# A change to a kernel

A Trainium2 kernel in raw Bass. Each change is traced through the code before it is run; then its result is given, and at the end why.

## The inputs

From the reference program:

~~~python
kernel_name = 'mk_prb_d1_jaxref_r4_9bbe10'
~~~

The reference program's inputs, by name, type and shape:

~~~text
L0_attn_x: float32 [2, 2048, 512]
L0_attn_Wq: float32 [512, 512]
L0_attn_bq: float32 [512]
L0_attn_Wk: float32 [512, 64]
L0_attn_bk: float32 [64]
L0_attn_Wv: float32 [512, 64]
L0_attn_bv: float32 [64]
L0_attn_Wo: float32 [512, 512]
L0_attn_bo: float32 [512]
L0_ffn_gate_w: float32 [512, 8]
L0_ffn_w_gate: float32 [8, 512, 352]
L0_ffn_w_up: float32 [8, 512, 352]
L0_ffn_w_down: float32 [8, 352, 512]
L0_ffn_sw_gate: float32 [512, 704]
L0_ffn_sw_up: float32 [512, 704]
L0_ffn_sw_down: float32 [704, 512]
~~~

## The kernel

This version passes the check below. Parts that the changes do not touch are left out, as marked.

~~~python
from contextlib import ExitStack
import concourse.bass as bass
from concourse import mybir
from concourse.alu_op_type import AluOpType as ALU
ACT = mybir.ActivationFunctionType
AX = mybir.AxisListType
F32 = mybir.dt.float32
F32R = mybir.dt.float32r
BF16 = mybir.dt.bfloat16
I32 = mybir.dt.int32
P = 128
MASKED = -3.0e38
EPS = 1e-5
def layer_kernel(nc, x, Wq, bq, Wk, bk, Wv, bv, Wo, bo, gate_w, w_gate, w_up, w_down,
                 sw_gate, sw_up, sw_down, out):
    B, T, D = x.shape
    E, _, H = w_gate.shape
    HS = sw_gate.shape[1]
    KV = Wk.shape[1]
    DH = 32
    NKV = KV // DH
    TILES = B * T // P
    DK = D // P
    HC = -(-H // P)
# ... lines 25 to 27 left out
    SLOT_TILES = 2 * B * T // P + E
    HG = P // DH
    GROUPS = D // P
    QB = 512
    NQB = T // QB
    KT = T // P
    SCALE = float(DH) ** -0.5
    KROWS = 3 * DH
    QROWS = KROWS + 2
# ... lines 37 to 40 left out
    def dram(name, shape, dt=F32):
        return nc.dram_tensor(name, shape, dt, kind="Internal").ap()
# ... lines 43 to 46 left out
    slot_d = dram("slot_token_scratch", (SLOT_TILES * P, 1), I32)
# ... lines 48 to 55 left out
    def wait(eng, sem, value):
        if not isinstance(value, int) or value > 0:
            eng.wait_ge(sem, value)
    def wait_apart(eng, sem, value, passed):
        if not isinstance(value, int) or value > 0:
            eng.wait_ge(sem, value)
            eng.sem_inc(passed, 1)
    outer = ExitStack()
    with outer:
        def keep(name, shape, dt=F32):
            return outer.enter_context(nc.sbuf_tensor(name, shape, dt))
        ident = keep("ident", [P, P])
        ident16 = keep("ident16", [P, P], BF16)
        below16 = keep("masked_above_diagonal", [P, P], BF16)
        above16 = keep("masked_below_diagonal", [P, P], BF16)
# ... lines 71 to 76 stand in the diff
            def sb(name, shape, dt=F32):
                return ctx.enter_context(nc.sbuf_tensor(name, shape, dt))
            def pb(name, shape, dt=F32):
                return ctx.enter_context(nc.psum_tensor(name, shape, dt))
            def sem(name):
                return ctx.enter_context(nc.semaphore(name))
            raw_in = sb("raw_in", [P, DK, C_END])
            raw_gu = sb("raw_gu", [P, DK, 2 * HS])
            raw_dn = sb("raw_dn", [P, SC, D])
            in_h, in_l = sb("in_h", [P, DK, C_END], F32R), sb("in_l", [P, DK, C_END], F32R)
            gu_h, gu_l = sb("gu_h", [P, DK, 2 * HS], F32R), sb("gu_l", [P, DK, 2 * HS], F32R)
# ... lines 88 to 95 left out
            seed = sb("seed", [P, 1], I32)
            newton = sb("newton", [P, 3, 3])
            xn = sb("xn", [P, D])
            xT_h, xT_l = sb("xT_h", [P, DK, P], F32R), sb("xT_l", [P, DK, P], F32R)
            q_sb = sb("q_sb", [P, D])
# ... lines 101 to 109 stand in the diff
            p_x = pb("p_x", [P, DK, P])
            p_q = pb("p_q", [P, D])
# ... lines 112 to 114 left out
            p_g, p_u = p_gu[:, 0:2, 0:HS // 2], p_gu[:, 2:4, 0:HS // 2]
# ... lines 116 to 121 left out
            x_loaded, xr_loaded, xr_ready = sem("x_loaded"), sem("xr_loaded"), sem("xr_ready")
            ln_step, xn_done = sem("ln_step"), sem("xn_done")
# ... lines 124 to 137 stand in the diff
                    body(t)
                body(TILES - 2)
# ... lines 140 to 209 left out
            def _(act):
                act.wait_ge(w_loaded[0], 64)
                act.activation(in_h[:], raw_in[:], ACT.Copy).then_inc(w_hi, 1)
                def xT_hi(t):
                    act.wait_ge(xT_done, t + 1)
                    wait(act, qkv_done, t)
                    wait(act, gu_done, t)
                    act.activation(xT_h[:], p_x[:], ACT.Copy).then_inc(xTh_done, 1)
                xT_hi(0)
                act.wait_ge(w_loaded[1], 32)
                act.activation(gu_h[:], raw_gu[:], ACT.Copy).then_inc(w_hi, 1)
                act.wait_ge(w_loaded[2], 32)
                act.activation(dn_h[:, 0:SC - 1, :], raw_dn[:, 0:SC - 1, :], ACT.Copy).then_inc(w_hi, 1)
                act.activation(dn_h[0:S_REST, SC - 1, :], raw_dn[0:S_REST, SC - 1, :], ACT.Copy).then_inc(w_hi, 1)
                def body(t):
                    before, here, after = has(t)
                    if before:
                        act.wait_ge(hT_done, t)
                        act.activation(hT_h[:], p_hT[:, 0:SC, :], ACT.Copy).then_inc(hTh_done, 1)
# ... lines 229 to 236 stand in the diff
                    if after:
                        xT_hi(t + 1)
                steps(act, body)
            @block.vector
            def _(dve):
                def normalise(t):
                    base = LN_STEPS * t
                    n = 0
                    def done(ins):
                        nonlocal n
                        n += 1
                        ins.then_inc(ln_step, 1)
                        dve.wait_ge(ln_step, base + n)
                    dve.wait_ge(x_loaded, 16 * (t + 1))
                    done(dve.bn_stats(stats[:], xs[:]))
                    dve.sem_inc(passed, 1)
                    done(dve.bn_aggr(mean_var[:], stats[:]))
                    done(dve.tensor_scalar_add(ve[:], mean_var[:, 1:2], EPS))
                    done(dve.tensor_scalar(seed[:], ve[:].bitcast(I32), 1, None, ALU.logical_shift_right))
                    done(dve.tensor_scalar(seed[:], seed[:], -1.0, float(0x5F3759DF), ALU.mult, ALU.add))
                    y = seed[:].bitcast(F32)
                    for i in range(3):
                        done(dve.scalar_tensor_tensor(out=newton[:, i, 0:1], in0=y, scalar=y, in1=ve[:],
                                                      op0=ALU.mult, op1=ALU.mult))
                        done(dve.tensor_scalar(newton[:, i, 1:2], newton[:, i, 0:1], -0.5, 1.5, ALU.mult, ALU.add))
                        done(dve.tensor_tensor(newton[:, i, 2:3], newton[:, i, 1:2], y, ALU.mult))
                        y = newton[:, i, 2:3]
                    assert n == LN_STEPS
                    wait(dve, xT_done, t)
                    wait(dve, xn_stored, 16 * t)
                    dve.tensor_scalar(xn[:], xs[:], mean_var[:, 0:1], y, ALU.subtract, ALU.mult).then_inc(xn_done, 1)
# ... lines 268 to 283 left out
                def body(t):
# ... lines 285 to 288 left out
                    if here:
                        dve.wait_ge(qkv_done, t + 1)
                        wait(dve, kT_done, t)
                        dve.tensor_tensor(k_raw[:], p_kv[:, 0:KV].rearrange("p (g d) -> p g d", g=NKV),
                                          bias[:, C_KV:C_KV + KV].rearrange("p (g d) -> p g d", g=NKV),
                                          ALU.add).then_inc(k_split, 1)
                        dve.tensor_tensor(v_all[:, bass.ds(t, 1), :], p_kv[:, KV:2 * KV].unsqueeze(1),
                                          bias[:, C_KV + KV:C_GATE].unsqueeze(1), ALU.add)
                        dve.tensor_copy(logits[:, bass.ds(t, 1), :], p_kv[:, 2 * KV:2 * KV + E].unsqueeze(1))
                        dve.wait_ge(k_split, 4 * t + 1)
                        dve.tensor_copy(k_aug[:, :, 0:DH], k_raw[:]).then_inc(k_split, 1)
                        dve.tensor_copy(k_aug[:, :, DH:2 * DH], k_raw[:]).then_inc(k_split, 1)
                        dve.wait_ge(k_split, 4 * t + 3)
                        dve.tensor_tensor(k_aug[:, :, 2 * DH:3 * DH], k_raw[:], k_aug[:, :, 0:DH],
                                          ALU.subtract).then_inc(k_split, 1)
                        wait(dve, q_stored, 16 * t)
                        dve.tensor_tensor(q_sb[:], p_q[:], bias[:, 0:D], ALU.add).then_inc(qkv_out, 1)
                    if after:
# ... lines 307 to 323 stand in the diff
                        if not (isinstance(t, int) and t < 2):
                            dve.wait_ge(y_stored, 16 * (t - 1))
                        dve.tensor_tensor(y_sb[:], p_dn[:], xr[:], ALU.add).then_inc(y_done, 1)
                steps(dve, body)
            @block.tensor
            def _(pe):
                def product(dst, lhs, rhs, chunks, k_rows=None):
                    n, last = 0, 3 * chunks - 1
                    for c in range(chunks):
                        rows = P if k_rows is None or c < chunks - 1 else k_rows
                        for a, b in ((0, 0), (0, 1), (1, 0)):
                            ins = pe.matmul(dst, lhs[a][0:rows, c, :], rhs[b](c, rows), start=(n == 0),
                                            stop=(n == last))
                            n += 1
                    return ins
                def transpose_x(t):
                    pe.wait_ge(xn_done, t + 1)
                    wait(pe, xTl_done, t)
                    for c in range(DK):
                        ins = pe.transpose(p_x[:, c, :], xn[:, c * P:(c + 1) * P], ident[:])
# ... lines 344 to 348 left out
                def body(t):
# ... lines 350 to 359 left out
                    if before:
                        pe.wait_ge(h_done, t)
                        for c in range(SC):
                            ins = pe.transpose(p_hT[:, c, :], h[:, c * P:(c + 1) * P], ident[:])
                        ins.then_inc(hT_done, 1)
                    if here:
                        if isinstance(t, int) and t == 0:
                            pe.wait_ge(w_lo, 2)
                        for n in range(4):
                            if n == 2:
                                wait(pe, hTl_done, t)
                            ins = product(p_gu[:, n, 0:HS // 2], (xT_h, xT_l),
# ... lines 372 to 374 left out
                        for g in range(NKV):
                            ins = pe.transpose(p_kT[:, g, :], k_aug[:, g, :].bitcast(F32), ident[:])
# ... lines 377 to 387 left out
        with ExitStack() as ctx:
            def sb(name, shape, dt=F32):
                return ctx.enter_context(nc.sbuf_tensor(name, shape, dt))
            def sem(name):
                return ctx.enter_context(nc.semaphore(name))
            rank = sb("rank", [P, E])
            earlier = sb("earlier", [P, P])
# ... lines 395 to 401 stand in the diff
            chosen = sb("chosen", [P, 2, TILES, E])
            both = sb("both", [P, TILES, E])
# ... lines 404 to 407 left out
            cnt = sb("cnt", [P, 4, E])
            cnt_i = sb("cnt_i", [P, 2, E], I32)
# ... lines 410 to 421 stand in the diff
            @block.gpsimd
            def _(pool):
# ... lines 424 to 427 left out
                pool.iota(token[:], [[P, TILES]], base=0, channel_multiplier=1).then_inc(made, 1)
                pool.memset(ones[:], 1.0).then_inc(made, 1)
# ... lines 430 to 432 left out
                pool.affine_select(out=earlier[:], in_=ones[:], pattern=[[1, P]], compare_op=ALU.is_gt, fill=0.0,
# ... lines 434 to 445 stand in the diff
                act.activation(score[:], tmp[:], ACT.Exp).then_inc(exp_done, 1)
            @block.tensor
            def _(pe):
# ... lines 449 to 451 left out
                pe.matmul(p_whole[:], ones[:], both[:], start=True, stop=True).then_inc(counted, 1)
            @block.vector
            def _(dve):
                n = 0
                def done(ins):
                    nonlocal n
                    n += 1
                    ins.then_inc(step, 1)
                    dve.wait_ge(step, n)
# ... lines 461 to 487 left out
                done(dve.tensor_scalar(cnt[:, 0, :], cnt_i[:, 1, :], float(P), None, ALU.mult))
                done(dve.tensor_tensor_scan(cnt[:, 1, :], cnt[:, 0, :], zeros[:, 0:E], 0.0, ALU.add, ALU.add))
                done(dve.tensor_tensor(cnt[:, 2, :], cnt[:, 1, :], cnt[:, 0, :], ALU.subtract))
                done(dve.tensor_tensor(within[:], within[:],
                                       cnt[:, 2, :].unsqueeze(1).to_broadcast([P, TILES, E]), ALU.add))
                for c in range(2):
                    done(dve.tensor_tensor(tmp[:], chosen[:, c], within[:], ALU.mult))
                    done(dve.tensor_reduce(slot_f[:, c, :], tmp[:], AX.X, ALU.add))
                done(dve.tensor_copy(slot_of[:], slot_f[:]))
# ... lines 497 to 503 stand in the diff
                                                  in1=owner[:, e - 1, :], op0=ALU.is_ge, op1=ALU.add))
                done(dve.tensor_copy(expert_of[:], owner[:, E - 2, :]))
        with ExitStack() as ctx:
            def sb(name, shape, dt=F32):
                return ctx.enter_context(nc.sbuf_tensor(name, shape, dt))
            def sem(name):
                return ctx.enter_context(nc.semaphore(name))
            UNITS = B * GROUPS
            k_next = sb("k_next", [QROWS, T], F32R)
            k_cur = sb("k_cur", [QROWS, T], F32R)
            v_cur = sb("v_cur", [P, KT, DH])
            ones = sb("ones_v", [P, DH])
            q_raw = sb("q_raw", [P, 2, 4, P])
            q_aug = sb("q_aug", [P, 2, 4, HG, QROWS], F32R)
            q_stack = sb("q_stack", [QROWS, 2, HG, T], F32R)
# ... lines 519 to 525 stand in the diff
            p_o = ctx.enter_context(nc.psum_tensor("p_o", [P, QB], F32))
            p_sum = ctx.enter_context(nc.psum_tensor("p_sum", [P, QB], F32))
            rows_set, k_loaded, kv_cur = sem("rows_set"), sem("k_loaded"), sem("kv_cur")
            q_loaded = [sem("q_loaded0"), sem("q_loaded1")]
            split_step, q_split = sem("split_step"), sem("q_split")
# ... lines 531 to 537 stand in the diff
                            for qb in range(NQB)]
                first = [[("t1", qb, h_) for h_ in range(HG)] for qb in range(NQB)]
                last = [[("t2", qb, h_) for h_ in range(HG)] for qb in range(NQB)]
                return [first[qb] + by_block[qb] + [("fin", qb)] + last[qb] for qb in range(NQB)]
            PREP = [a for blk in preparation() for a in blk]
            NUMBER = {}
# ... lines 544 to 547 left out
            STEPS = [(qb, kt) for qb in range(NQB) for kt in range(4 * (qb + 1))]
            NS = len(STEPS)
# ... lines 550 to 581 left out
            def _(sp):
                sp.wait_ge(rows_set, 2)
                sp.dma_start(k_next[0:KROWS, :].bitcast(F32), k_d[:, 0, :]).then_inc(k_loaded, 16)
                def load_q(u, qb):
                    slot = qb % 2
                    wait(sp, q_split, 4 * u + qb - 1)
                    src = q_d.rearrange("t p d -> p t d")[:, bass.ds(u // GROUPS * KT + 4 * qb, 4),
                                                          bass.ds(u % GROUPS * P, P)]
                    sp.dma_start(q_raw[:, slot], src).then_inc(q_loaded[slot], 16)
                def store_o(u, qb):
                    sp.wait_ge(o_ready, 4 * u + qb + 1)
                    dst = at_d[bass.ds(u, 1), :, qb * QB:(qb + 1) * QB].rearrange("a p q -> (a p) q")
                    sp.dma_start(dst, o_sb[:, qb % 2]).then_inc(o_stored[qb % 2], 16)
                for qb in range(NQB):
                    load_q(0, qb)
                def pair(i, work):
                    for half in range(2):
                        u = 2 * i + half
                        if half == 0 and not (isinstance(i, int) and i == UNITS // 2 - 1):
                            sp.wait_ge(kv_cur, 2 * (i + 1))
                            if isinstance(i, int):
                                sp.wait_ge(prep_read, len([a for a in ahead if a[0] != "fin"]))
                            sp.dma_start(k_next[0:KROWS, :].bitcast(F32), k_d[:, bass.ds(i + 1, 1), :].rearrange(
                                "r a t -> r (a t)")).then_inc(k_loaded, 16)
                        more = work[half] is not beside_none
                        for qb in range(NQB):
                            if more and qb < NQB:
                                load_q(u + 1, qb)
                            store_o(u, qb)
                units(sp, pair)
                for s in o_stored:
                    sp.wait_ge(s, 16 * 2 * UNITS)
            @block.gpsimd
            def _(pool):
                def split(u):
                    for qb in range(NQB):
                        slot = qb % 2
                        pool.wait_ge(q_loaded[slot], 16 * (2 * u + qb // 2 + 1))
                        wait(pool, aug_read, 4 * u + qb - 1)
                        pool.sem_inc(passed, 1)
                        raw = q_raw[:, slot].rearrange("p t (h d) -> p t h d", h=HG)
                        pool.tensor_copy(q_aug[:, slot, :, :, 0:DH], raw).then_inc(split_step, 1)
                        pool.tensor_copy(q_aug[:, slot, :, :, 2 * DH:3 * DH], raw).then_inc(split_step, 1)
# ... lines 625 to 635 stand in the diff
                    act.activation(k_cur[0:KROWS, :], k_next[0:KROWS, :].bitcast(F32), ACT.Copy).then_inc(kv_cur, 1)
                    for half in range(2):
                        u = 2 * i + half
                        for s, (qb, kt) in enumerate(STEPS):
                            q0 = q_first(qb, kt)
                            for pr in range(2):
                                act.wait_ge(sc_done, 2 * (NS * u + s) + pr + 1)
                                wait(act, pv_done, NS * u + s - 1)
# ... lines 644 to 649 stand in the diff
                FIN_STEPS = 2
                def atom(u, a):
                    qb = a[1]
                    if a[0] == "fin":
                        base = FIN_STEPS * (4 * u + qb)
                        dve.wait_ge(prep_read, ATOMS * u + NUMBER[("s", qb, HG - 1, 3, qb)] + 1)
                        n = 4 * HG * (qb + 1)
                        dve.tensor_reduce(row_max[:, qb % 2], chunk_max[:, qb % 2, 0:n].rearrange(
                            "p (r c) -> p r c", c=qb + 1), AX.X, ALU.max).then_inc(fin_step, 1)
                        dve.wait_ge(fin_step, base + 1)
                        rows = row_max[:, qb % 2].rearrange("p (h t) -> p t h", h=HG).unsqueeze(3)
                        hi = q_aug[:, qb % 2, :, :, KROWS:KROWS + 1]
                        dve.tensor_scalar(hi, rows, -1.0, None, ALU.mult).then_inc(fin_step, 1)
                        dve.wait_ge(fin_step, base + 2)
                        dve.scalar_tensor_tensor(out=q_aug[:, qb % 2, :, :, KROWS + 1:QROWS], in0=rows, scalar=-1.0,
                                                 in1=hi, op0=ALU.mult, op1=ALU.subtract).then_inc(max_done, 1)
                        return
                    n = NUMBER[a]
                    dve.wait_ge(prep_made, ATOMS * u + n + 1)
                    bank = p_prep[:, n % 2]
                    if a[0] == "s":
                        _, qb, h_, qt, c = a
                        at = (h_ * 4 + qt) * (qb + 1) + c
                        keys = 512 if c < qb else (qt + 1) * P
                        dve.tensor_reduce(chunk_max[:, qb % 2, at:at + 1], bank[:, 0:keys], AX.X,
                                          ALU.max).then_inc(prep_read, 1)
                    else:
                        _, qb, h_ = a
                        r0, r1 = (0, KROWS) if a[0] == "t1" else (KROWS, QROWS)
                        dve.tensor_copy(q_stack[r0:r1, par(u), h_, qb * QB:(qb + 1) * QB],
                                        bank[r0:r1, :]).then_inc(prep_read, 1)
                parity = {"of": 0}
                def par(u):
                    return parity["of"]
                def beside_step(u, half, atoms):
# ... lines 685 to 697 stand in the diff
                for a in ahead:
                    parity["of"] = 0
                    atom(0, a)
                def pair(i, work):
                    wait(dve, pv_done, NS * 2 * i)
                    dve.tensor_copy(v_cur[:], v_all[:, bass.ds(2 * i // GROUPS * KT, KT),
                                                    bass.ds(i % NKV * DH, DH)]).then_inc(kv_cur, 1)
# ... lines 705 to 713 stand in the diff
                def atom(u, half, ahead_by, a):
                    if a[0] == "fin":
                        return
                    n, qb, slot, par = NUMBER[a], a[1], a[1] % 2, (half + ahead_by) % 2
                    u = u + ahead_by
                    wait(pe, prep_read, ATOMS * u + n - 1)
                    bank = p_prep[:, n % 2]
                    if a[0] == "s":
                        _, qb, h_, qt, c = a
                        pe.wait_ge(prep_read, ATOMS * u + NUMBER[("t1", qb, h_)] + 1)
                        keys = keys_of(half, ahead_by) if keys_from is None else keys_from
                        q0 = qb * QB + qt * P
                        lhs = q_stack[0:KROWS, par, h_, q0:q0 + P]
                        if c < qb:
                            ins = pe.matmul(bank[:, 0:512], lhs, keys[0:KROWS, c * 512:(c + 1) * 512], start=True,
                                            stop=True)
                        else:
                            pe.matmul(bank[:, 0:(qt + 1) * P], lhs, keys[0:KROWS, c * 512:c * 512 + (qt + 1) * P],
                                      start=True, stop=False)
                            ins = pe.matmul(bank[:, qt * P:(qt + 1) * P], ident16[:], below16[:], start=False,
                                            stop=True)
                    else:
                        _, qb, h_ = a
                        if a[0] == "t1":
                            pe.wait_ge(q_split, 4 * u + qb + 1)
                            rows = KROWS
                        else:
                            pe.wait_ge(max_done, 4 * u + qb + 1)
                            rows = QROWS
                        for qt in range(4):
                            ins = pe.transpose(bank[0:rows, qt * P:(qt + 1) * P],
                                               q_aug[:, slot, qt, h_, 0:rows].bitcast(F32), ident[:])
                        if a[0] == "t2" and h_ == HG - 1:
                            ins.then_inc(prep_made, 1)
                            pe.wait_ge(prep_made, ATOMS * u + n + 1)
# ... lines 749 to 782 stand in the diff
                for a in ahead:
                    atom(0, 0, 0, a)
                keys_from = None
                def pair(i, work):
# ... lines 787 to 802 stand in the diff
                return ctx.enter_context(nc.sbuf_tensor(name, shape, dt))
            def pb(name, shape):
                return ctx.enter_context(nc.psum_tensor(name, shape, F32))
            def sem(name):
                return ctx.enter_context(nc.semaphore(name))
            w_gu = sb("w_gu", [P, E, DK, 2, H])
            w_dn = sb("w_dn", [P, E, HC, D])
            slot_token = sb("slot_token", [P, SLOT_TILES], I32)
# ... lines 811 to 819 stand in the diff
            p_x = pb("p_xr", [P, DK, P])
            p_g, p_u = pb("p_gr", [P, 512]), pb("p_ur", [P, 512])
            p_hT = pb("p_hTr", [P, HC, P])
            p_y = pb("p_yr", [P, D])
            w_loaded, slots_loaded, padded = sem("w_loaded_r"), sem("slots_loaded"), sem("padded")
# ... lines 825 to 834 stand in the diff
                body(1, 1)
                with eng.Fori(1, SLOT_TILES // 2 - 1) as i:
# ... lines 837 to 877 left out
            def _(act):
                def body(t, k):
                    before, here, after = has(t)
                    if here and isinstance(t, int) and t == 0:
                        act.wait_ge(xT_done, 1)
                        act.activation(xT[:], p_x[:], ACT.Copy).then_inc(xT_out, 1)
                    if before:
                        act.wait_ge(hT_done, t)
                        act.activation(hT[:], p_hT[:], ACT.Copy).then_inc(hT_out, 1)
# ... lines 887 to 893 stand in the diff
                    if before:
                        act.wait_ge(y_out, t)
# ... lines 896 to 899 left out
            def _(dve):
                dve.wait_ge(padded, 1)
# ... lines 902 to 916 stand in the diff
                            dve.wait_ge(y_stored, 16 * (t - 1))
# ... lines 918 to 920 left out
            def _(pe):
                def transpose_x(t, k):
                    pe.wait_ge(gathered[k], 16 * (t // 2 + 1))
                    wait(pe, xT_out, t)
                    for c in range(DK):
                        ins = pe.transpose(p_x[:, c, :], xg[:, k, c * P:(c + 1) * P], ident[:])
                    ins.then_inc(xT_done, 1)
                def expert(t):
                    pe.sem_inc(passed_pe, 1)
                    return pe.value_load(expert_of[0:1, bass.ds(t, 1)], min_val=0, max_val=E - 1)
                transpose_x(0, 0)
                def body(t, k):
                    before, here, after = has(t)
                    if before:
                        pe.wait_ge(h_done, t)
                        for c in range(HC):
                            ins = pe.transpose(p_hT[:, c, :], h[:, c * P:(c + 1) * P], ident[:])
                        ins.then_inc(hT_done, 1)
                    if here:
# ... lines 940 to 942 left out
                        for n, dst in enumerate((p_g, p_u)):
                            for c in range(DK):
                                w = w_gu[:, bass.ds(e, 1), c, n, :].rearrange("p a n -> p (a n)")
                                ins = pe.matmul(dst[:, 0:H], xT[:, c, :], w, start=(c == 0), stop=(c == DK - 1))
# ... lines 947 to 960 left out
        with ExitStack() as ctx:
            def sb(name, shape, dt=F32):
                return ctx.enter_context(nc.sbuf_tensor(name, shape, dt))
            def sem(name):
                return ctx.enter_context(nc.semaphore(name))
# ... lines 966 to 1067 left out
~~~

## The check

Each version is built for the chip and then run in the instruction-level simulator with its race detector on. The run must end, and the outputs must be finite and agree with the reference within bounds. A version can fail by a data race, a semaphore race, a deadlock, NaN or inf, wrong values, a read of memory that it has not written, or a refusal by the build. The simulator fills memory that was never written with NaN and refuses most reads of bytes that still belong to an earlier tile.

## Change 1, to the kernel above

~~~diff
--- before.py
+++ after.py
@@ -71,6 +71,8 @@
         logits = keep("logits", [P, TILES, E])
         v_all = keep("v_all", [P, TILES, KV])
         slot_of = keep("slot_of", [P, 2, TILES], I32)
+        token = keep("token", [P, TILES], I32)
+        row_i = keep("row_i", [P, 2, 2, TILES], I32)
         weight_of = keep("weight_of", [P, 2, TILES])
         expert_of = keep("expert_of", [P, SLOT_TILES], I32)
         with ExitStack() as ctx:
@@ -101,9 +103,7 @@
             k_raw = sb("k_raw", [P, NKV, DH])
             k_aug = sb("k_aug", [P, NKV, KROWS], F32R)
             k_sb = sb("k_sb", [KROWS, NKV, P], F32R)
-            eg = sb("eg", [P, HS])
-            sig = sb("sig", [P, HS])
-            gs = sb("gs", [P, HS])
+            act_g = sb("act_g", [P, HS])
             h = sb("h", [P, SC * P])
             hT_h, hT_l = sb("hT_h", [P, SC, P], F32R), sb("hT_l", [P, SC, P], F32R)
             y_sb = sb("y_sb", [P, D])
@@ -124,14 +124,13 @@
             xT_done, xTh_done, xTl_done = sem("xT_done"), sem("xTh_done"), sem("xTl_done")
             qkv_done, qkv_out, k_split = sem("qkv_done"), sem("qkv_out"), sem("k_split")
             kT_done, kT_out = sem("kT_done"), sem("kT_out")
-            gu_done, eg_done, h_step, h_done = sem("gu_done"), sem("eg_done"), sem("h_step"), sem("h_done")
+            gu_done, silu_done, h_done = sem("gu_done"), sem("silu_done"), sem("h_done")
             hT_done, hTh_done, hTl_done = sem("hT_done"), sem("hTh_done"), sem("hTl_done")
             dn_done, y_done = sem("dn_done"), sem("y_done")
             passed = sem("passed")
             xn_stored, q_stored, k_stored, y_stored = (sem("xn_stored"), sem("q_stored"), sem("k_stored"),
                                                        sem("y_stored"))
             LN_STEPS = 14
-            H_STEPS = 3
             def steps(eng, body):
                 body(0)
                 with eng.Fori(1, TILES - 2) as t:
@@ -229,8 +228,8 @@
                     if here:
                         act.wait_ge(gu_done, t + 1)
                         wait(act, h_done, t)
-                        act.activation(eg[:].rearrange("p (a n) -> p a n", a=2), p_g, ACT.Exp,
-                                       scale=-1.0).then_inc(eg_done, 1)
+                        act.activation(act_g[:].rearrange("p (a n) -> p a n", a=2), p_g,
+                                       ACT.Silu).then_inc(silu_done, 1)
                         act.wait_ge(kT_done, t + 1)
                         wait(act, k_stored, 16 * t)
                         act.activation(k_sb[:], p_kT, ACT.Copy).then_inc(kT_out, 1)
@@ -307,17 +306,10 @@
                         normalise(t + 1)
                         xT_lo(t + 1)
                     if here:
-                        def done(ins, n):
-                            ins.then_inc(h_step, 1)
-                            dve.wait_ge(h_step, H_STEPS * t + n)
-                        dve.wait_ge(eg_done, t + 1)
-                        done(dve.tensor_scalar_add(sig[:], eg[:], 1.0), 1)
-                        done(dve.reciprocal(sig[:], sig[:]), 2)
-                        done(dve.tensor_tensor(gs[:].rearrange("p (a n) -> p a n", a=2), p_g,
-                                               sig[:].rearrange("p (a n) -> p a n", a=2), ALU.mult), 3)
+                        dve.wait_ge(silu_done, t + 1)
                         wait(dve, hT_done, t)
                         dve.tensor_tensor(h[:, 0:HS].rearrange("p (a n) -> p a n", a=2), p_u,
-                                          gs[:].rearrange("p (a n) -> p a n", a=2), ALU.mult).then_inc(h_done, 1)
+                                          act_g[:].rearrange("p (a n) -> p a n", a=2), ALU.mult).then_inc(h_done, 1)
                     if before:
                         dve.wait_ge(dn_done, t)
                         dve.wait_ge(xr_ready, t)
@@ -395,7 +387,6 @@
             ones = sb("ones", [P, P])
             zeros = sb("zeros", [P, TILES])
             tile_start = sb("tile_start", [P, SLOT_TILES])
-            token = sb("token", [P, TILES], I32)
             score = sb("score", [P, TILES, E])
             tmp = sb("tmp", [P, TILES, E])
             left = sb("left", [P, TILES, E])
@@ -410,12 +401,11 @@
             owner = sb("owner", [P, E, SLOT_TILES])
             slot_f = sb("slot_f", [P, 2, TILES])
             zero_slots = sb("zero_slots", [P, SLOT_TILES], I32)
-            row_i = sb("row_i", [P, 2, 2, TILES], I32)
             p_within = ctx.enter_context(nc.psum_tensor("p_within", [P, TILES, E], F32))
             p_whole = ctx.enter_context(nc.psum_tensor("p_whole", [P, TILES, E], F32))
             made, step, exp_done, counted = sem("made"), sem("step"), sem("exp_done"), sem("counted")
             score_ready, both_ready = sem("score_ready"), sem("both_ready")
-            slots_ready, cleared, scattered = sem("slots_ready"), sem("cleared"), sem("scattered")
+            cleared = sem("cleared")
             def over_e(ap):
                 return ap.unsqueeze(2).to_broadcast([P, TILES, E])
             block = ctx.enter_context(nc.Block())
@@ -434,12 +424,6 @@
                                    base=0, channel_multiplier=-1).then_inc(made, 1)
                 pool.dma_start(slot_d.rearrange("(p t) o -> p (t o)", p=P), zero_slots[:]).then_inc(cleared, 16)
                 pool.wait_ge(cleared, 16)
-                pool.wait_ge(slots_ready, 1)
-                for c in range(2):
-                    for t in range(TILES):
-                        pool.indirect_dma_start(slot_d, bass.IndirectOffsetOnAxis(row_i[:, 1, c, t:t + 1], 0),
-                                                token[:, t:t + 1], None).then_inc(scattered, 16)
-                pool.wait_ge(scattered, 16 * 2 * TILES)
             @block.scalar
             def _(act):
                 act.wait_ge(score_ready, 1)
@@ -497,7 +481,7 @@
                 done(dve.tensor_scalar(row_i[:, 0], slot_of[:], P.bit_length() - 1, None, ALU.logical_shift_right))
                 done(dve.tensor_scalar(slot_f[:], slot_f[:], float(SLOT_TILES), None, ALU.mult))
                 dve.scalar_tensor_tensor(out=row_i[:, 1], in0=row_i[:, 0], scalar=float(1 - P * SLOT_TILES),
-                                         in1=slot_f[:], op0=ALU.mult, op1=ALU.add).then_inc(slots_ready, 1)
+                                         in1=slot_f[:], op0=ALU.mult, op1=ALU.add)
                 done(dve.tensor_scalar(owner[:, 0, :], tile_start[:], cnt[:, 1, 0:1], None, ALU.is_ge))
                 for e in range(1, E - 1):
                     done(dve.scalar_tensor_tensor(out=owner[:, e, :], in0=tile_start[:], scalar=cnt[:, 1, e:e + 1],
@@ -519,7 +503,9 @@
             chunk_max = sb("chunk_max", [P, 2, 4 * HG * NQB])
             row_max = sb("row_max", [P, 2, 4 * HG])
             probs = sb("probs", [P, 2, HG, QB])
-            inv_sum = sb("inv_sum", [P, QB])
+            o_raw = sb("o_raw", [P, 2, QB])
+            sum_raw = sb("sum_raw", [P, 2, QB])
+            inv_sum = sb("inv_sum", [P, 2, QB])
             o_sb = sb("o_sb", [P, 2, QB])
             p_prep = ctx.enter_context(nc.psum_tensor("p_prep", [P, 2, 512], F32))
             p_sc = ctx.enter_context(nc.psum_tensor("p_sc", [P, HG, QB], F32))
@@ -531,7 +517,8 @@
             prep_made, prep_read = sem("prep_made"), sem("prep_read")
             fin_step, max_done, aug_read = sem("fin_step"), sem("max_done"), sem("aug_read")
             sc_done, exp_done, pv_done = sem("sc_done"), sem("exp_done2"), sem("pv_done")
-            norm_step, o_ready, passed = sem("norm_step"), sem("o_ready"), sem("passed_a")
+            o_out, inv_done, o_ready = sem("o_out"), sem("inv_done"), sem("o_ready")
+            scattered, passed = sem("scattered"), sem("passed_a")
             o_stored = [sem("o_stored0"), sem("o_stored1")]
             def preparation():
                 by_block = [[("s", qb, h_, qt, c) for h_ in range(HG) for qt in range(4) for c in range(qb + 1)]
@@ -625,11 +612,31 @@
                         pool.wait_ge(split_step, 2 * (4 * u + qb + 1))
                         pool.tensor_tensor(q_aug[:, slot, :, :, DH:2 * DH], raw, q_aug[:, slot, :, :, 0:DH],
                                            ALU.subtract).then_inc(q_split, 1)
+                def weigh_out(u, qb):
+                    n, slot = 4 * u + qb, qb % 2
+                    pool.wait_ge(inv_done, 4 * (n + 1))
+                    wait(pool, o_stored[slot], 16 * (2 * u + qb // 2))
+                    pool.tensor_tensor(o_sb[:, slot], o_raw[:, slot], inv_sum[:, slot], ALU.mult).then_inc(o_ready, 1)
                 split(0)
+                for c in range(2):
+                    for t in range(TILES):
+                        pool.indirect_dma_start(slot_d, bass.IndirectOffsetOnAxis(row_i[:, 1, c, t:t + 1], 0),
+                                                token[:, t:t + 1], None).then_inc(scattered, 16)
+                pool.wait_ge(scattered, 16 * 2 * TILES)
                 with pool.Fori(1, UNITS) as u:
                     split(u)
+                    for qb in range(NQB):
+                        weigh_out(u - 1, qb)
+                for qb in range(NQB):
+                    weigh_out(UNITS - 1, qb)
             @block.scalar
             def _(act):
+                def take_out(u, qb):
+                    slot = qb % 2
+                    act.wait_ge(pv_done, NS * u + starts[qb + 1])
+                    wait(act, o_ready, 4 * u + qb - 1)
+                    act.activation(o_raw[:, slot], p_o[:], ACT.Copy).then_inc(o_out, 1)
+                    act.activation(sum_raw[:, slot], p_sum[:], ACT.Copy).then_inc(o_out, 1)
                 def pair(i, work):
                     act.wait_ge(k_loaded, 16 * (i + 1))
                     wait(act, pv_done, NS * 2 * i)
@@ -644,6 +651,9 @@
                                 act.activation(probs[:, s % 2, 2 * pr:2 * pr + 2, q0:QB],
                                                p_sc[:, 2 * pr:2 * pr + 2, q0:QB], ACT.Exp,
                                                scale=SCALE).then_inc(exp_done, 1)
+                            if s in starts[1:]:
+                                take_out(u, qb - 1)
+                        take_out(u, NQB - 1)
                 units(act, pair)
             @block.vector
             def _(dve):
@@ -685,13 +695,13 @@
                     for ahead_by, a in atoms:
                         parity["of"] = (half + ahead_by) % 2
                         atom(u + ahead_by, a)
-                def normalise(u, qb):
-                    n = 4 * u + qb
-                    dve.wait_ge(pv_done, NS * u + starts[qb + 1])
-                    dve.reciprocal(inv_sum[:], p_sum[:]).then_inc(norm_step, 1)
-                    dve.wait_ge(norm_step, n + 1)
-                    wait(dve, o_stored[qb % 2], 16 * (2 * u + qb // 2))
-                    dve.tensor_tensor(o_sb[:, qb % 2], p_o[:], inv_sum[:], ALU.mult).then_inc(o_ready, 1)
+                def invert(u, qb, piece):
+                    n, slot, w = 4 * u + qb, qb % 2, QB // 4
+                    if piece == 0:
+                        dve.wait_ge(o_out, 2 * (n + 1))
+                        wait(dve, o_ready, n - 1)
+                    dve.reciprocal(inv_sum[:, slot, piece * w:(piece + 1) * w],
+                                   sum_raw[:, slot, piece * w:(piece + 1) * w]).then_inc(inv_done, 1)
                 dve.memset(k_next[KROWS:QROWS, :].bitcast(F32), 1.0).then_inc(rows_set, 1)
                 dve.memset(k_cur[KROWS:QROWS, :].bitcast(F32), 1.0).then_inc(rows_set, 1)
                 dve.memset(ones[:], 1.0).then_inc(rows_set, 1)
@@ -705,9 +715,16 @@
                     for half in range(2):
                         u = 2 * i + half
                         for s, (qb, kt) in enumerate(STEPS):
-                            beside_step(u, half, work[half][s])
-                            if s + 1 == starts[qb + 1]:
-                                normalise(u, qb)
+                            atoms = work[half][s]
+                            if s in starts[1:]:
+                                cut = [len(atoms) * j // 4 for j in range(5)]
+                                for j in range(4):
+                                    invert(u, qb - 1, j)
+                                    beside_step(u, half, atoms[cut[j]:cut[j + 1]])
+                            else:
+                                beside_step(u, half, atoms)
+                        for j in range(4):
+                            invert(u, NQB - 1, j)
                 units(dve, pair)
             @block.tensor
             def _(pe):
@@ -749,34 +766,33 @@
                             pe.sem_inc(aug_read, 1)
                             return
                     ins.then_inc(prep_made, 1)
-                def scores(u, half, s):
+                def scores(u, half, s, h_):
                     qb, kt = STEPS[s]
                     q0 = q_first(qb, kt)
-                    if kt == 0:
+                    if kt == 0 and h_ == 0:
                         pe.wait_ge(prep_read, ATOMS * u + NUMBER[("t2", qb, HG - 1)] + 1)
-                    for pr in range(2):
-                        wait(pe, exp_done, 2 * (NS * u + s) + pr - 1)
-                        for h_ in (2 * pr, 2 * pr + 1):
-                            diagonal = kt >= 4 * qb
-                            ins = pe.matmul(p_sc[:, h_, q0:QB], k_cur[:, kt * P:(kt + 1) * P],
-                                            q_stack[:, half, h_, qb * QB + q0:(qb + 1) * QB], start=True,
-                                            stop=not diagonal)
-                            if diagonal:
-                                ins = pe.matmul(p_sc[:, h_, q0:q0 + P], ident16[:], above16[:], start=False,
-                                                stop=True)
+                    if h_ % 2 == 0:
+                        wait(pe, exp_done, 2 * (NS * u + s) + h_ // 2 - 1)
+                    diagonal = kt >= 4 * qb
+                    ins = pe.matmul(p_sc[:, h_, q0:QB], k_cur[:, kt * P:(kt + 1) * P],
+                                    q_stack[:, half, h_, qb * QB + q0:(qb + 1) * QB], start=True,
+                                    stop=not diagonal)
+                    if diagonal:
+                        ins = pe.matmul(p_sc[:, h_, q0:q0 + P], ident16[:], above16[:], start=False, stop=True)
+                    if h_ % 2 == 1:
                         ins.then_inc(sc_done, 1)
-                def weigh(u, s):
+                def weigh(u, s, dst, lhs):
                     qb, kt = STEPS[s]
                     q0 = q_first(qb, kt)
-                    pe.wait_ge(exp_done, 2 * (NS * u + s) + 2)
-                    if kt == 0:
-                        wait(pe, o_ready, 4 * u + qb)
-                    first, last = kt == 0, s + 1 == starts[qb + 1]
-                    for dst, lhs in ((p_o, v_cur[:, kt, :]), (p_sum, ones[:])):
-                        for h_ in range(HG):
-                            ins = pe.matmul(dst[h_ * DH:(h_ + 1) * DH, q0:QB], lhs, probs[:, s % 2, h_, q0:QB],
-                                            start=first, stop=last)
-                    ins.then_inc(pv_done, 1)
+                    if dst is p_o:
+                        pe.wait_ge(exp_done, 2 * (NS * u + s) + 2)
+                        if kt == 0:
+                            wait(pe, o_out, 2 * (4 * u + qb))
+                    for h_ in range(HG):
+                        ins = pe.matmul(dst[h_ * DH:(h_ + 1) * DH, q0:QB], lhs, probs[:, s % 2, h_, q0:QB],
+                                        start=(kt == 0), stop=(s + 1 == starts[qb + 1]))
+                    if dst is p_sum:
+                        ins.then_inc(pv_done, 1)
                 keys_from = k_next
                 pe.wait_ge(rows_set, 3)
                 pe.wait_ge(k_loaded, 16)
@@ -787,16 +803,23 @@
                     pe.wait_ge(kv_cur, 2 * (i + 1))
                     for half in range(2):
                         u = 2 * i + half
-                        scores(u, half, 0)
+                        for h_ in range(HG):
+                            scores(u, half, 0, h_)
                         if half == 1 and work[1] is not beside_none:
                             pe.wait_ge(k_loaded, 16 * (i + 2))
                         for s in range(NS):
                             mine = work[half][s]
-                            for ahead_by, a in mine:
-                                atom(u, half, ahead_by, a)
-                            if s + 1 < NS:
-                                scores(u, half, s + 1)
-                            weigh(u, s)
+                            products = [lambda h_=h_: scores(u, half, s + 1, h_) for h_ in range(HG)
+                                        ] if s + 1 < NS else []
+                            products.append(lambda: weigh(u, s, p_o, v_cur[:, STEPS[s][1], :]))
+                            products.append(lambda: weigh(u, s, p_sum, ones[:]))
+                            late = s + 1 < NS and STEPS[s + 1][1] == 0
+                            gaps = 1 if late else len(products)
+                            for j, product_ in enumerate(products):
+                                if j < gaps:
+                                    for ahead_by, a in mine[len(mine) * j // gaps:len(mine) * (j + 1) // gaps]:
+                                        atom(u, half, ahead_by, a)
+                                product_()
                 units(pe, pair)
         with ExitStack() as ctx:
             def sb(name, shape, dt=F32):
@@ -811,9 +834,7 @@
             index = sb("index", [P, 2], I32)
             xg = sb("xg", [P, 2, D])
             xT = sb("xT", [P, DK, P])
-            eg = sb("eg_r", [P, H])
-            sig = sb("sig_r", [P, H])
-            gs = sb("gs_r", [P, H])
+            act_g = sb("act_gr", [P, H])
             h = sb("h_r", [P, HC * P])
             hT = sb("hT", [P, HC, P])
             ye = sb("ye", [P, D])
@@ -825,10 +846,9 @@
             passed, passed_pe = sem("passed_r"), sem("passed_pe")
             index_set, gathered = sem("index_set"), [sem("gathered0"), sem("gathered1")]
             xT_done, xT_out = sem("xT_done_r"), sem("xT_out_r")
-            gu_done, eg_done, h_step, h_done = sem("gu_done_r"), sem("eg_done_r"), sem("h_step_r"), sem("h_done_r")
+            gu_done, silu_done, h_done = sem("gu_done_r"), sem("silu_done_r"), sem("h_done_r")
             hT_done, hT_out, y_done, y_out, y_stored = (sem("hT_done_r"), sem("hT_out_r"), sem("y_done_r"),
                                                         sem("y_out_r"), sem("y_stored_r"))
-            H_STEPS = 3
             W_DMAS = 4
             def both_slots(eng, body, upto):
                 body(0, 0)
@@ -887,7 +907,7 @@
                     if here:
                         act.wait_ge(gu_done, t + 1)
                         wait(act, h_done, t)
-                        act.activation(eg[:], p_g[:, 0:H], ACT.Exp, scale=-1.0).then_inc(eg_done, 1)
+                        act.activation(act_g[:], p_g[:, 0:H], ACT.Silu).then_inc(silu_done, 1)
                     if after:
                         act.wait_ge(xT_done, t + 2)
                         act.activation(xT[:], p_x[:], ACT.Copy).then_inc(xT_out, 1)
@@ -902,15 +922,9 @@
                 def body(t, k):
                     before, here, after = has(t)
                     if here:
-                        def done(ins, n):
-                            ins.then_inc(h_step, 1)
-                            dve.wait_ge(h_step, H_STEPS * t + n)
-                        dve.wait_ge(eg_done, t + 1)
-                        done(dve.tensor_scalar_add(sig[:], eg[:], 1.0), 1)
-                        done(dve.reciprocal(sig[:], sig[:]), 2)
-                        done(dve.tensor_tensor(gs[:], p_g[:, 0:H], sig[:], ALU.mult), 3)
+                        dve.wait_ge(silu_done, t + 1)
                         wait(dve, hT_done, t)
-                        dve.tensor_tensor(h[:, 0:H], p_u[:, 0:H], gs[:], ALU.mult).then_inc(h_done, 1)
+                        dve.tensor_tensor(h[:, 0:H], p_u[:, 0:H], act_g[:], ALU.mult).then_inc(h_done, 1)
                     if before:
                         dve.wait_ge(y_done, t)
                         if not (isinstance(t, int) and t < 2):
~~~

### Trace

1. Hunks in order.
- Lines 71, 395, 410: `token` and `row_i` move to the outer stack.
- 101, 124, 229, 307: shared expert; `eg`, `sig`, `gs`, `eg_done`, `h_step` give way to `act_g`, `silu_done`, `ACT.Silu`.
- 410, 434, 497: routing block loses its scatter, with `slots_ready` and `scattered`.
- 519, 531: attention gains `o_raw`, `sum_raw`, two-slot `inv_sum`, and semaphores `o_out`, `inv_done`, `scattered`; `norm_step` goes.
- 625: Pool gains `weigh_out` and the scatter; ACT gains `take_out`.
- 644: ACT calls `take_out`.
- 685, 705: DVE `normalise` becomes `invert` in four pieces.
- 749, 787: PE `scores` and `weigh` split into single products interleaved with atoms.
- 811, 825, 887, 902: routed experts get the Silu form.

2. Shared expert. ACT waits `gu_done >= t + 1` and `h_done >= t`, writes `act_g` from `p_g`, increments `silu_done`. DVE waits `silu_done >= t + 1`, reads `act_g` and `p_u`, writes `h`, increments `h_done`. At t=0 the `h_done` wait is skipped; at t=1 it requires 1, so DVE has finished with the previous `act_g`. DVE no longer reads `p_g`; ACT's read ends before `silu_done`, and `h_done` follows it. One PSUM operand for DVE, one for ACT. `x * sigmoid(x)` is Silu, so the value is the same function. Closed by `wait(act, h_done, t)`.

3. Routed experts. Same chain with `silu_done_r`, `h_done_r`; `act_g[P, H]` is written whole before the DVE product. Closed by `dve.wait_ge(silu_done, t + 1)`.

4. Scatter inputs. `token` is written by `pool.iota` under `made`; `row_i[:, 1]` by DVE in the routing block, now with no increment of its own. Further `done(...)` operations follow it on DVE, and the scatter lies in the next block. Whether the block's exit orders DVE with Pool, the printed lines do not say. The zero fill of `slot_d` is waited for by `pool.wait_ge(cleared, 16)`, so the scatter follows it. `pool.wait_ge(scattered, 16 * 2 * TILES)` takes the full count before Pool goes on. No fault shown.

5. PE products and ACT evacuation. Four `scores` calls per step: `h_` 0 and 2 wait for `exp_done`, `h_` 1 and 3 increment `sc_done`, so two increments per step as before. `weigh` on `p_o` waits, `weigh` on `p_sum` increments `pv_done`, one per step. For block qb the first `weigh` waits `o_out >= 2 * (4 * u + qb)`: both copies of each earlier block. ACT's `take_out(u, qb)` waits `pv_done >= NS * u + starts[qb + 1]`. With NQB = 4, starts are 0, 4, 12, 24, 40. At s=4 ACT first does its exponentials of step 4, then waits `pv_done >= 4`, which PE's weigh of step 3 gives before it needs anything further from ACT. PE's weigh of step 4 waits `o_out >= 2`, which ACT gives. That crossing closes.

6. Evacuation slots. `take_out` waits `o_ready >= 4u + qb - 1`, so the slot used two blocks earlier has been consumed by `weigh_out`. `invert` waits `o_out >= 2(n+1)` on piece 0 and `o_ready >= n - 1`; four increments of `inv_done` per block match `pool.wait_ge(inv_done, 4 * (n + 1))`. Pool uses only SBUF: `o_raw`, `inv_sum`, `o_sb`, so the Trainium skill's PSUM page, which bars GpSimd from PSUM, is respected. Counts agree.

7. Who produces `o_ready` now, and when? Previously DVE's `normalise` incremented it. Now only `weigh_out` on Pool does. Pool's program is
`split(0)`, the scatter, then `with pool.Fori(1, UNITS) as u: split(u)` followed by `weigh_out(u - 1, qb)`. So the first increment, by `weigh_out(0, 0)`, stands behind the whole of `split(1)`. Can `split(1)` finish before it?

8. Needs of `split(1)`: `pool.wait_ge(q_loaded[slot], 16 * (2 * u + qb // 2 + 1))`.
- qb=0: `q_loaded[0] >= 48`; loads on slot 0 are (0,0), (0,2), (1,0).
- qb=1: `q_loaded[1] >= 48`; loads on slot 1 are (0,1), (0,3), (1,1).
- qb=2: `q_loaded[0] >= 64`, needing (1,2). qb=3: `q_loaded[1] >= 64`, needing (1,3).

9. SP, unchanged, issues these. It begins with `load_q(0, qb)` for the four blocks; those need `q_split` up to 2, which `split(0)` gives. Then for unit 0:
`if more and qb < NQB: load_q(u + 1, qb)` and next `store_o(u, qb)`.
- `load_q(1, 0)`: waits `q_split >= 3`; `split(0)` reaches 4 provided PE frees the `q_aug` slots. Issued; `q_loaded[0]` becomes 48.
- `store_o(0, 0)`: `sp.wait_ge(o_ready, 4 * u + qb + 1)`, that is `o_ready >= 1`.
- `load_q(1, 1)` is written after that wait.

10. Suspicion: is this a ring? SP stands at `o_ready >= 1`. The increment comes from Pool's `weigh_out(0, 0)`. Pool stands in `split(1)`, qb=1, at `q_loaded[1] >= 48`, having 32. The missing 16 comes from `load_q(1, 1)`, behind SP's wait. Pool waits for SP and SP for Pool.

11. Tests against escape.
- Another increment of `o_ready`? The diff removes DVE's; only `weigh_out` carries one.
- Could `q_loaded[1]` be raised otherwise? Only `load_q` carries it, 16 per transfer, and two have gone to slot 1.
- Could the later DMA be issued past the wait? SP's wait is an instruction of its stream ahead of `dma_start`, and its sequencer does not pass it.
- Could Pool reach `weigh_out` first? The loop body places all four blocks of `split(u)` before it.
- Is NQB too small for the ring? `o_stored` is drained at `16 * 2 * UNITS` on each of two slots, so there are four blocks per unit; two suffice.
- If `more` were false for unit 0, `split(1)` would never be fed, which also hangs.
The former code had no ring, because DVE's `normalise(0, 0)` did not depend on `split(1)`.

12. What follows: ACT's `take_out(0, 2)` waits `o_ready >= 1` too and stops, then PE at its weigh of block 3. All engines stall with no schedule freedom, since every edge is program order or a semaphore.

13. Space: attention adds 10 KiB per partition (`o_raw` 4, `sum_raw` 4, `inv_sum` 2) and the two kept buffers are small. Slices such as `inv_sum[:, slot, ...]` are of legal form.

14. Weighing. The only certain fault is the ring of step 10, met in unit 0 of attention on every schedule. The unsignalled `row_i` write of step 4 is only a possibility that rests on the block's exit. Forecast: the run stops with SP waiting for `o_ready` and Pool for `q_loaded[1]`.

Verdict before the run: it deadlocks (chance of passing: 3 in 100).

### Result

The version deadlocked.

~~~text
DeadlockException: Deadlock detected!
simulate(): machine quiescent with 7 timeline(s) still parked — deadlock:
  Core 0: PL waits for SP, SP waits for PL.
  The program has branches, so an instruction said to be still to come may never run.
  Core 0: PL is stuck at I-1666 (EventSemaphore, just before kernel.py:610): q_loaded1 (Sem144) is 32 and must be >= 48. SP I-1189 (DMACopy, kernel.py:577) would add 16, but comes 1 instruction after I-1187, where SP is stuck; 9 more instructions would add to it.
  Core 0: SP is stuck at I-1187 (DMACopy, kernel.py:581): o_ready (Sem157) is 0 and must be >= 1. PL I-1715 (TensorTensor, kernel.py:619) would add 1, but comes 18 instructions after I-1666, where PL is stuck; 7 more instructions would add to it.
  Core 0: ACT is stuck at I-1913 (Activation, kernel.py:638): o_ready (Sem157) is 0 and must be >= 1. PL I-1715 (TensorTensor, kernel.py:619) would add 1, but comes 18 instructions after I-1666, where PL is stuck; 7 more instructions would add to it.
  Core 0: PE is stuck at I-8649 (EventSemaphore, just before kernel.py:761): prep_read (Sem148) is 192 and must be >= 193. DVE I-4404 (TensorCopy, kernel.py:689) would add 1, but comes 2 instructions after I-4401, where DVE is stuck; 959 more instructions would add to it.
  Core 0: DVE is stuck at I-4401 (EventSemaphore, just before kernel.py:703): o_out (Sem155) is 4 and must be >= 6. ACT I-1913 (Activation, kernel.py:638) would add 1, but ACT is stuck at it; 43 more instructions would add to it.
~~~

## Trying a fix

Step 10 found this ring: PL I-1666 has `q_loaded1` 32 against 48, SP I-1187 has `o_ready` 0 against 1. The change placed `weigh_out` behind all of `split(u)`. Pool can alternate the two by block; reordering SP alone would leave later loads waiting on blocked splits.

~~~diff
--- before.py
+++ after.py
@@ -601,6 +601,6 @@
             @block.gpsimd
             def _(pool):
-                def split(u):
-                    for qb in range(NQB):
+                def split(u, blocks=range(NQB)):
+                    for qb in blocks:
                         slot = qb % 2
                         pool.wait_ge(q_loaded[slot], 16 * (2 * u + qb // 2 + 1))
@@ -625,6 +625,6 @@
                 pool.wait_ge(scattered, 16 * 2 * TILES)
                 with pool.Fori(1, UNITS) as u:
-                    split(u)
                     for qb in range(NQB):
+                        split(u, (qb,))
                         weigh_out(u - 1, qb)
                 for qb in range(NQB):
~~~

With blocks numbered n = 4u + qb, `split` of n needs a load behind the store of n - 5, whose `weigh_out` is now earlier, and `aug_read` of n - 2. That read precedes `take_out` of n - 2, the first to need `weigh_out` of n - 4. Counts and space are unchanged. Silu accuracy and races in later, unreached code remain the risk, a moderate one. Chance of passing: 85 in 100.

The patched version passed the check.

The pass confirms the alternation as a cure in the simulator (not run on a chip), with SP's order kept. It gives up running later splits ahead of `weigh_out`. "would leave later loads waiting on blocked splits" is false if SP issues all four first: they go out, and `split(1)` stops at `aug_read >= 5`. "the first to need" is false: `store_o` of n - 4 needs that `weigh_out` too, harmlessly. Silu on a chip stays untested.

## Why change 1 failed

A wait holds back all later instructions on its queue, as the code and the message show. In the earlier passing kernel the SP order and the whole-unit `split` were the same; DVE's increment of `o_ready`, outside Pool's order, protected them. The Trainium skill's page on hangs lists unsatisfiable waits as a cause, so a chip would hang too (not run).

The trace in hindsight. The forecast of a deadlock was right; steps 7 to 10 decided it.

Step 12 is false in "then PE at its weigh of block 3". PE stops earlier, in an atom of unit 1's preparation, at a wait for `prep_read` from DVE, which stands in `invert(0, 2, 0)` for want of `o_out`; `o_out` is 4, which is enough for block 2's first `weigh`. The next `weigh` to lack ACT's copies would have been block 3's first, which needs 6 and comes after that atom.

Step 4's doubt about the unsignalled `row_i` write rested on the block's exit. The patched version leaves that write and the scatter as they were and passes, so the doubt was no fault under this check.

To carry over. When an increment moves to another engine, list what stands before it in that engine's program, and check whether any of that needs, directly or through other engines, an instruction placed behind a wait on the same increment.
